# A change to a kernel

A Trainium2 kernel in Tile for eight cores. Each change is traced through the code before it is run; then its result is given, and at the end why.

## The inputs

From the reference program:

~~~python
kernel_name = 'mk_seq_postln_d1_jaxref_r8_7c0e26'
_drawn_inputs = setup_float32
def setup_float32(seed: int=0):
    np.random.seed(seed)
    _w = jnp.asarray
    def _L0_attn_setup():
        import jax, jax.numpy as jnp
        import numpy as np
        B, T, D = (1, 256, 512)
        H, G = (32, 8)
        HD = D // H
        REP = H // G
        KV_DIM = 2 * HD * G
        key = jax.random.key(0)
        k0, k1, k2, k3 = jax.random.split(key, 4)
        x = jax.random.normal(k0, (B, T, D), dtype=jnp.float32)
        Wq = jax.random.normal(k1, (D, D), dtype=jnp.float32) * 0.02
        Wkv = jax.random.normal(k2, (D, KV_DIM), dtype=jnp.float32) * 0.02
        Wo = jax.random.normal(k3, (D, D), dtype=jnp.float32) * 0.02
        bo = jnp.zeros((D,), dtype=jnp.float32)
        return {'x': x, 'Wq': Wq, 'Wkv': Wkv, 'Wo': Wo, 'bo': bo}
    _L0_attn_in = _L0_attn_setup()
    def _L0_ffn_setup():
        import jax, jax.numpy as jnp
        import numpy as np
        B_, S, D_IN, D_OUT = (4, 256, 512, 512)
        N, RANK, ALPHA = (8, 16, 32)
        SCALE = ALPHA / RANK
        key = jax.random.key(0)
        kx, ka, kb, kw, kbias = jax.random.split(key, 5)
        x = jax.random.normal(kx, (B_, S, D_IN), dtype=jnp.float32)
        lora_A = jax.random.normal(ka, (N, RANK, D_IN), dtype=jnp.float32) * (1.0 / np.sqrt(D_IN))
        lora_B = jax.random.normal(kb, (N, D_OUT, RANK), dtype=jnp.float32) * (1.0 / np.sqrt(RANK))
        W = jax.random.normal(kw, (D_OUT, D_IN), dtype=jnp.float32) * (1.0 / np.sqrt(D_IN))
        bias = jax.random.normal(kbias, (D_OUT,), dtype=jnp.float32) * 0.01
        lora_weights = jnp.full((N,), 1.0 / N, dtype=jnp.float32)
        return {'x': x, 'lora_A': lora_A, 'lora_B': lora_B, 'W': W, 'bias': bias, 'lora_weights': lora_weights}
    _L0_ffn_in = _L0_ffn_setup()
    _d = {'L0_attn_x': _L0_attn_in['x'], 'L0_attn_Wq': _L0_attn_in['Wq'], 'L0_attn_Wkv': _L0_attn_in['Wkv'], 'L0_attn_Wo': _L0_attn_in['Wo'], 'L0_attn_bo': _L0_attn_in['bo'], 'L0_ffn_lora_A': _L0_ffn_in['lora_A'], 'L0_ffn_lora_B': _L0_ffn_in['lora_B'], 'L0_ffn_W': _L0_ffn_in['W'], 'L0_ffn_bias': _L0_ffn_in['bias'], 'L0_ffn_lora_weights': _L0_ffn_in['lora_weights']}
    _x0 = _d['L0_attn_x']
    _d['L0_attn_x'] = jax.random.normal(jax.random.fold_in(jax.random.key(0), 1), (1, 1024, 512), dtype=_x0.dtype)
    del _x0
    return _d
def setup_float32(seed=0):
    import zlib
    import numpy as np
    out = dict(_drawn_inputs(seed))
    spreads = {'L0_attn_bo': (0.0, 0.1), 'L0_ffn_lora_weights': (0.125, 0.2)}
    factors = {'L0_attn_Wq': 8.0, 'L0_attn_Wkv': 3.362, 'L0_attn_Wo': 3.759, 'L0_ffn_bias': 8.0}
    for name, (base, spread) in spreads.items():
        noise = np.random.default_rng([zlib.crc32(name.encode()), seed]).standard_normal(out[name].shape)
        drawn = base * np.exp(spread * noise) if base else spread * noise
        out[name] = jnp.asarray(drawn.astype(out[name].dtype))
    for name, factor in factors.items():
        out[name] = (out[name] * factor).astype(out[name].dtype)
    return out
def setup_inputs():
    return {k: jnp.asarray(v).astype(jnp.bfloat16) for k, v in setup_float32(0).items()}
~~~

## The kernel

This version passes the check below.

~~~python
import contextlib
import math
import numpy as np
import ml_dtypes
import concourse.bass as bass
import concourse.tile as tile
from concourse import mybir
from concourse.libnrt import PhysicalAddress, get_dma_mask_from_physical, logical_to_physical_core_id
BF = mybir.dt.bfloat16
F32 = mybir.dt.float32
U32 = mybir.dt.uint32
ACT = mybir.ActivationFunctionType
ALU = mybir.AluOpType
ENG = mybir.EngineType
AX = mybir.AxisListType
EPS = 1e-5
def input_shard_spec():
    return {
        "L0_ffn_W": ("hbm", ("core_a", "core_b")),
        "L0_ffn_lora_A": (None, None, ("core_a", "core_b")),
        "L0_ffn_lora_B": (None, "hbm", None),
    }
def kernel(tc, ins, outs):
    nc = tc.nc
    x = ins["L0_attn_x"]
    wq, wkv, wo, bo = ins["L0_attn_Wq"], ins["L0_attn_Wkv"], ins["L0_attn_Wo"], ins["L0_attn_bo"]
    la, lb, w, bias, lw = (ins["L0_ffn_lora_A"], ins["L0_ffn_lora_B"], ins["L0_ffn_W"],
                           ins["L0_ffn_bias"], ins["L0_ffn_lora_weights"])
    out = outs[0]
    k_, i_ = np.arange(128)[:, None], np.arange(16)[None, :]
    tab_np = np.zeros((8, 128, 22), np.float32)
    for c in range(8):
        tab_np[c, :, :16] = k_ <= 8 * i_ + c
        tab_np[c, :, 16] = (np.arange(128) // 16) % 2 == 0
        tab_np[c, :, 17] = (np.arange(128) // 16) % 2 == 1
        tab_np[c, :, 18 + c % 2] = 1
        if c // 4 == c % 2:
            tab_np[c, :, 20 + c // 2 % 2] = 1
    tab_d = nc.inline_tensor(tab_np.astype(ml_dtypes.bfloat16), name="tab")
    cap_np = np.where(np.arange(512) <= 8 * np.arange(64)[None, :, None] + np.arange(8)[:, None, None], 3e38, -3e38)
    cap_d = nc.inline_tensor(cap_np.astype(ml_dtypes.bfloat16), name="cap")
    gm_d = nc.inline_tensor((np.arange(128)[:, None] // 16 == np.arange(8)).astype(np.float32), name="gm")
    with (
        tc.sbuf_pool(name="const", bufs=1) as cp,
        tc.sbuf_pool(name="xr", bufs=3) as xp,
        tc.sbuf_pool(name="pp", bufs=6) as pp,
        tc.sbuf_pool(name="wk", bufs=2) as wk,
        tc.psum_pool(name="pS", bufs=1) as pS,
        tc.psum_pool(name="pacc", bufs=1) as pacc,
        tc.psum_pool(name="pj", bufs=2) as pj,
        contextlib.ExitStack() as stack,
        tc.manual_schedule(engines={ENG.PE, ENG.Activation, ENG.DVE, ENG.Pool, ENG.SP}),
    ):
        xs = cp.tile([128, 512], BF, name="xs")
        tab = cp.tile([128, 22], BF, name="tab")
        wq_s = cp.tile([128, 4, 512], BF, name="wq_s")
        wkv_s = cp.tile([128, 4, 256], BF, name="wkv_s")
        xa = cp.tile([128, 4, 512], BF, name="xa")
        xo = cp.tile([128, 512], BF, name="xo")
        wo_s = cp.tile([128, 4, 512], BF, name="wo_s")
        w_s = cp.tile([128, 2, 128], BF, name="w_s")
        la_s = cp.tile([128, 128], BF, name="la_s")
        lb_s = cp.tile([128, 2, 8, 16], BF, name="lb_s")
        lw_s = cp.tile([128, 8], BF, name="lw_s")
        bo_s = cp.tile([1, 512], BF, name="bo_s")
        bias_s = cp.tile([1, 512], BF, name="bias_s")
        xr = x[0].rearrange("(kb p) d -> p kb d", p=128)
        xi = x[0].rearrange("(i c) d -> i c d", c=8)
        wq_r = wq.rearrange("(kt p) n -> p kt n", p=128)
        nc.scalar.dma_start(out=wq_s[:, 0:2], in_=wq_r[:, 0:2])
        nc.scalar.dma_start(out=xa[:, 0, :], in_=xr[:, 0, :])
        nc.scalar.preload_act_table_set("natural_log_exp_and_others")
        pid = nc.sync.partition_id()
        nc.sync.dma_start(out=xs[:].unsqueeze(1), in_=xi[:, bass.ds(pid, 1), :])
        nc.sync.dma_start(out=wq_s[:, 2:4], in_=wq_r[:, 2:4])
        nc.sync.dma_start(out=wkv_s[:], in_=wkv.rearrange("(kt p) n -> p kt n", p=128))
        nc.sync.dma_start(out=tab[:].unsqueeze(1), in_=tab_d.rearrange("c k i -> k c i")[:, bass.ds(pid, 1), :])
        nc.sync.dma_start(out=xa[:, 1, :], in_=xr[:, 1, :])
        nc.sync.dma_start(out=xa[:, 2:4, :], in_=xr[:, 2:4, :])
        nc.sync.dma_start(out=xo[:].unsqueeze(1), in_=xr[:, bass.ds(4 + pid // 2, 1), :])
        for ob in range(2):
            nc.sync.dma_start(out=lb_s[:, ob], in_=lb.rearrange("n (ob o) r -> o ob n r", o=128)[:, ob])
        nc.sync.dma_start(out=lw_s[:], in_=lw[:].unsqueeze(0).to_broadcast([128, 8]))
        nc.sync.dma_start(out=la_s[:], in_=la.rearrange("n r d -> (n r) d"))
        nc.sync.dma_start(out=w_s[:], in_=w.rearrange("(ob p) n -> p ob n", p=128))
        wo_v = wo.rearrange("(g r d) n -> r g d n", g=8, r=4)
        for r in range(4):
            nc.sync.dma_start(out=wo_s[:, r, :], in_=wo_v[r])
        nc.sync.dma_start(out=bo_s[:], in_=bo[:].unsqueeze(0))
        nc.sync.dma_start(out=bias_s[:], in_=bias[:].unsqueeze(0))
        zero = cp.tile([128, 512], BF, name="zero")
        vp = cp.tile([128, 8, 8, 32], BF, name="vp")
        oz = cp.tile([128, 2, 32], BF, name="oz")
        row1 = cp.tile([1, 128], BF, name="row1")
        epst = cp.tile([128, 1], F32, name="epst")
        mhalf = cp.tile([64, 1], F32, name="mhalf")
        ocol = cp.tile([128, 2], BF, name="ocol")
        ident = cp.tile([128, 128], BF, name="ident")
        osq = cp.tile([128, 64], BF, name="osq")
        share = cp.tile([128, 384], BF, name="share")
        shares = cp.tile([128, 8, 384], BF, name="shares")
        every = [cp.tile([64, 7, 512], BF, name=f"every{h}") for h in range(2)]
        nc.vector.memset(zero[:], 0.0)
        nc.vector.memset(vp[:].rearrange("p a b c -> p (a b c)").bitcast(U32), 0)
        nc.vector.memset(oz[:], 0.0)
        for e in range(2):
            nc.vector.memset(oz[:, e, 16 * e : 16 * e + 16], 1.0)
        nc.gpsimd.memset(ident[:], 1.0)
        nc.gpsimd.affine_select(out=ident[:], in_=ident[:], compare_op=ALU.is_equal, fill=0.0, base=0,
                                pattern=[[-1, 128]], channel_multiplier=1)
        nc.vector.memset(row1[:], 1.0)
        nc.gpsimd.memset(epst[:], EPS)
        nc.gpsimd.memset(mhalf[:], -0.5)
        nc.vector.memset(ocol[:, 0:1], 1.0 / 512)
        nc.vector.memset(ocol[:, 1:2], -1.0 / 512)
        nc.vector.memset(osq[:], 1.0 / 512)
        cap = cp.tile([64, 512], BF, name="cap")
        gm = cp.tile([128, 8], F32, name="gm")
        nc.sync.dma_start(out=cap[:].unsqueeze(1), in_=cap_d.rearrange("c i k -> i c k")[:, bass.ds(pid, 1), :])
        nc.sync.dma_start(out=gm[:], in_=gm_d[:, :])
        ones = cp.tile([128, 1], BF, name="ones")
        nc.gpsimd.memset(ones[:], 1.0)
        for h in range(2):
            nc.gpsimd.memset(every[h][:].rearrange("p a b -> p (a b)").bitcast(U32), 0)
        S = [pS.tile([128, 3 - s, 512], F32, name=f"S{s}") for s in range(2)]
        acc = pacc.tile([128, 2, 4, 64], F32, name="acc")
        def warm(k):
            for _ in range(k):
                nc.tensor.matmul(acc[:].rearrange("p e r i -> p (e r i)"), lhsT=zero[:, 0:128], rhs=zero[:], start=True, stop=True)
        warm(6)
        xTs = {}
        def transpose_block(key, src, evac, bank=None):
            if bank is None:
                ps = pj.tile([128, 4, 128], BF, name="tp", tag="pj")
            else:
                ps = bank.bitcast(BF)[:, 0:512].rearrange("p (t i) -> p t i", t=4)
            for t in range(4):
                nc.tensor.transpose(ps[:, t, :], src[:, 128 * t : 128 * t + 128], ident[:])
            dst = cp.tile([128, 4, 128], BF, name="xsT") if key == "own" else xp.tile([128, 4, 128], BF, name="xT")
            evac(dst[:], ps[:])
            xTs[key] = dst
        def dve_copy(o, i):
            nc.vector.tensor_copy(o, i)
        def act_copy(o, i):
            nc.scalar.copy(o, i)
        kT = cp.tile([128, 4, 128], BF, name="kT")
        wqr = cp.tile([128, 4, 4, 128], BF, name="wqr")
        wkc = cp.tile([128, 4, 128], BF, name="wkc")
        evod = cp.tile([128, 6], F32, name="evod")
        qT = [cp.tile([128, 4, 128], BF, name=f"qT{p}") for p in range(2)]
        wk_v = wkv_s[:].rearrange("p kt (g two d) -> p kt two g d", g=8, two=2)
        def project_T(kb, bank=None):
            transpose_block(kb, xo[:] if kb == "share" else xa[:, kb, :], dve_copy, bank)
        def values(kbs):
            return vp[:, kbs].rearrange("p m (j e) (x d) -> p m j (e x) d", e=2, d=16)[:, :, :, 0::3, :]
        def project_KV(kb, bank=None):
            if bank is None:
                ps = pj.tile([128, 2, 128], F32, name="kvps", tag="pj")
            else:
                ps = bank[:, 0:256].rearrange("p (a k) -> p a k", a=2)
            for t in range(4):
                nc.tensor.matmul(ps[:, 0, :], lhsT=wkc[:, t, :], rhs=xTs[kb][:, t, :], start=(t == 0), stop=(t == 3),
                                 skip_group_check=True)
            for t in range(4):
                nc.tensor.matmul(ps[:, 1, :], lhsT=xTs[kb][:, t, :], rhs=wk_v[:, t, 1], start=False, stop=(t == 3),
                                 skip_group_check=True)
            if kb == "share":
                kpart = wk.tile([128, 128], F32, name="kpart")
                nc.vector.tensor_scalar(kpart[:], ps[:, 0, :], evod[:, 2:3], None, op0=ALU.mult)
                nc.vector.scalar_tensor_tensor(share[:, 0:128], ps[:, 1, :], evod[:, 3:4], kpart[:], op0=ALU.mult, op1=ALU.add)
                return
            nc.vector.tensor_copy(kT[:, kb, :], ps[:, 0, :])
            nc.vector.tensor_copy(values(slice(kb, kb + 1))[:, 0], ps[:, 1, :].rearrange("p (j e d) -> p j e d", j=4, e=2))
        def project_Q(h, banks=None):
            hs = slice(64 * h, 64 * h + 64)
            for k in range(2):
                bank = banks[k] if banks else pj.tile([128, 512], F32, name="qps", tag="pj")[:]
                qps = bank[:, 0:128].rearrange("p (r i) -> p r i", r=2)
                for r in range(2):
                    for t in range(4):
                        nc.tensor.matmul(qps[:, r], lhsT=wqr[:, t, 2 * k + r, :], rhs=xTs["own"][:, t, hs],
                                         start=(t == 0), stop=(t == 3))
                for e in range(2):
                    o = qT[e][:, 2 * k : 2 * k + 2, hs]
                    if h == 0 and k == 0:
                        nc.scalar.activation(o, qps, ACT.Copy, scale=evod[:, e : e + 1])
                    else:
                        nc.vector.tensor_scalar(o, qps, evod[:, e : e + 1], None, op0=ALU.mult)
        def units(h, *blocks):
            res = []
            for kbs in blocks:
                for j in range(4):
                    parts, col = [], 0
                    for kb in kbs:
                        wi = 64 - max(0, 16 * kb - 64 * h)
                        parts.append((kb, col, wi))
                        col += 8 * wi
                    res.append((h, j, parts, col))
            return res
        rest = units(0, (0,), (1,), (2, 3))
        batches = []
        for later in (units(1, (0,), (1,), (2,), (4,), (5,), (6, 7), (3,)), None):
            while rest:
                k = 1 if len(batches) == 1 else 3 - len(batches) % 2
                batches.append(rest[:k])
                rest = rest[k:]
            if later:
                NA, rest = len(batches), later
        P_of = {}
        def runs(n):
            b = batches[n]
            cuts = [k for k in range(len(b)) if k == 0 or b[k][2] != b[k - 1][2]] + [len(b)]
            return [(a, z - a, b[a][0], b[a][2], b[a][3]) for a, z in zip(cuts, cuts[1:])]
        def keys(kb):
            return kT[:, kb, :] if kb < 4 else shares[:, 2 * (kb - 4), 0:128]
        def spread_values():
            v = shares[:].rearrange("p (m two) f -> p m two f", two=2)[:, :, 1, 0:128]
            for m in range(4):
                nc.vector.tensor_copy(values(slice(4 + m, 5 + m))[:, 0], v[:, m].rearrange("p (j e d) -> p j e d", j=4, e=2))
        def matmuls(n):
            res = []
            for e in range(2):
                for k in range(2):
                    for b, (h, j, parts, width) in enumerate(batches[n]):
                        if k < len(parts):
                            kb, col, wi = parts[k]
                            res.append((b, h, j, e, k, kb, col + 4 * e * wi, wi))
            return res
        def scores(n):
            for b, h, j, e, k, kb, col, wi in matmuls(n):
                nc.tensor.matmul(S[n % 2][:, b, col : col + 4 * wi].rearrange("p (r i) -> p r i", r=4),
                                 lhsT=keys(kb)[32 * j : 32 * j + 32],
                                 rhs=qT[e][32 * j : 32 * j + 32, :, 64 * h + 64 - wi : 64 * h + 64],
                                 start=(e == 0 and k == 0), stop=True, skip_group_check=True)
        def exps(n):
            P = P_of[n] = pp.tile([128, 3, 512], BF, name="P")
            spans = []
            for b, nb, h, parts, width in runs(n):
                if spans and spans[-1][2] == width:
                    spans[-1][1] += nb
                else:
                    spans.append([b, nb, width])
            for b, nb, width in spans:
                nc.scalar.activation(P[:, b : b + nb, 0:width], S[n % 2][:, b : b + nb, 0:width], ACT.Exp, scale=0.25)
        def masks(n):
            for b, nb, h, parts, width in runs(n):
                for kb, col, wi in parts:
                    if kb // 4 == h:
                        P = P_of[n][:, b : b + nb, col : col + 8 * wi].rearrange("p b (g i) -> p b g i", g=8)[:, :, :, 0:16]
                        eng = nc.gpsimd if kb % 4 < 2 else nc.vector
                        eng.tensor_tensor(P, P, tab[:, 0:16].unsqueeze(1).unsqueeze(1).to_broadcast([128, nb, 8, 16]),
                                          op=ALU.mult)
        where = [(n, b) for n, batch in enumerate(batches) for b in range(len(batch))]
        rows = [[(n, b, batches[n][b]) for n, b in where[k : k + 4]] for k in range(0, len(where), 4)]
        def weigh(row):
            parts = rows[row][0][2][2]
            h = rows[row][0][2][0]
            for e in range(2):
                for kb, col, wi in parts:
                    for a in range(2):
                        for n, b, (_, j, _, _) in rows[row]:
                            nc.tensor.matmul(acc[32 * j : 32 * j + 32, a, :, 64 - wi : 64],
                                             lhsT=oz[:, e, :] if a else vp[:, kb, 2 * j + e, :],
                                             rhs=P_of[n][:, b, col + 4 * e * wi : col + 4 * e * wi + 4 * wi].rearrange(
                                                 "p (r i) -> p r i", r=4),
                                             start=(kb == 0 and e == 0 and a == 0), stop=(row == len(rows) - 1),
                                             skip_group_check=True)
        def spin(k):
            for _ in range(k):
                nc.tensor.matmul(S[0][:, 2, :], lhsT=zero[:, 0:128], rhs=zero[:], start=True, stop=True)
        lw2 = cp.tile([128, 8], F32, name="lw2")
        lbs = cp.tile([128, 2, 128], BF, name="lbs")
        idf = cp.tile([128, 2, 128], BF, name="idf")
        bsT = cp.tile([128, 256], BF, name="bsT")
        wsum = cp.tile([128, 4], F32, name="wsum")
        woc = cp.tile([128, 4, 512], BF, name="woc")
        bsum = cp.tile([1, 1], F32, name="bsum")
        boc = cp.tile([1, 512], BF, name="boc")
        nmr = cp.tile([1, 2, 128], BF, name="nmr")
        def scale_lora():
            nc.gpsimd.tensor_scalar(lw2[:], lw_s[:], 2.0, None, op0=ALU.mult)
            for ob in range(2):
                nc.gpsimd.tensor_scalar(idf[:, ob, :], ident[:], evod[:, 4 + ob : 5 + ob], None, op0=ALU.mult)
                nc.gpsimd.tensor_tensor(lbs[:, ob].rearrange("p (n r) -> p n r", n=8), lb_s[:, ob],
                                        lw2[:].unsqueeze(2).to_broadcast([128, 8, 16]), op=ALU.mult)
        def center_wo(r):
            nc.vector.tensor_scalar(woc[:, r, :], wo_s[:, r, :], 1.0 / 512, 0.0, op0=ALU.mult, op1=ALU.add,
                                    accum_out=wsum[:, r : r + 1])
            nc.vector.tensor_scalar(woc[:, r, :], wo_s[:, r, :], wsum[:, r : r + 1], None, op0=ALU.subtract)
        def center_bo():
            nc.vector.tensor_scalar(boc[:], bo_s[:], 1.0 / 512, 0.0, op0=ALU.mult, op1=ALU.add, accum_out=bsum[:])
            nc.vector.tensor_scalar(boc[:], bo_s[:], bsum[:], None, op0=ALU.subtract)
        def lora_T():
            bps = pj.tile([128, 2, 128], BF, name="bps", tag="pj")
            for ob in range(2):
                nc.tensor.transpose(bps[:, ob, :], lbs[:, ob, :], ident[:])
            nc.vector.tensor_copy(bsT[:], bps[:].rearrange("p a b -> p (a b)"))
        def ffn_weight():
            wps = pj.tile([128, 256], F32, name="wps", tag="pj")
            nc.tensor.matmul(wps[:], lhsT=la_s[:], rhs=bsT[:], start=True, stop=False, skip_group_check=True)
            for ob in range(2):
                o = wps[:, 128 * ob : 128 * ob + 128]
                nc.tensor.matmul(o, lhsT=w_s[:, ob, :], rhs=ident[:], start=False, stop=False, skip_group_check=True)
                nc.tensor.matmul(o, lhsT=ident[:], rhs=idf[:, ob, :], start=False, stop=True, skip_group_check=True)
            nc.vector.tensor_copy(share[:, 128:384], wps[:])
        def exchange():
            sem = cc.sems[2]
            inc = cc.remote_dma_broadcast_einops(shares[:], share[:], remote_sem=sem, repeat="R p f -> S p R f")
            cc.wait_inc(sem, inc, acquire=[shares[:]])
        def own_mean():
            mps = pj.tile([1, 128], F32, name="mps", tag="pj")
            for t in range(4):
                nc.tensor.matmul(mps[:], lhsT=ocol[:, 1:2], rhs=xTs["own"][:, t, :], start=(t == 0), stop=(t == 3))
            nc.vector.tensor_copy(nmr[:, 0, :], mps[:])
            nc.vector.tensor_tensor(nmr[:, 1, :], mps[:], nmr[:, 0, :], op=ALU.subtract)
        T = [dict(mine=cp.tile([64, 512], BF, name=f"mine{h}")) for h in range(2)]
        def spare(rows=128):
            return pj.tile([rows, 512], F32, name="tail", tag="pj")[:]
        def collect(h):
            accv = acc[:].rearrange("p a r i -> p a (r i)")
            if h == 0:
                T[0]["sums"] = wk.tile([128, 2, 256], F32, name="sums")
                nc.vector.tensor_copy(T[0]["sums"][:], accv)
                T[0]["sums"] = T[0]["sums"][:]
            else:
                T[1]["sums"] = accv
        def normalise(h):
            sums = T[h]["sums"]
            lnl = wk.tile([128, 256], F32, name="lnl")
            rec = T[h]["rec"] = wk.tile([128, 256], F32, name="rec")
            ctxT = T[h]["ctxT"] = wk.tile([128, 4, 64], BF, name="ctxT")
            nc.scalar.activation(lnl[:], sums[:, 1], ACT.Ln)
            nc.scalar.activation(rec[:], lnl[:], ACT.Exp, scale=-1.0)
            nc.vector.tensor_tensor(ctxT[:].rearrange("p r i -> p (r i)"), sums[:, 0], rec[:], op=ALU.mult)
        def y_at(h, t):
            yp = T[h]["yp"]
            return yp[0][:, 64 * t : 64 * t + 64] if len(yp) == 1 else yp[t // 2][:, 64 * (t % 2) : 64 * (t % 2) + 64]
        def y_start(h, banks=None):
            hs = slice(64 * h, 64 * h + 64)
            T[h]["yp"] = banks or [spare()]
            for t in range(4):
                nc.tensor.matmul(y_at(h, t), lhsT=ident[:], rhs=xTs["own"][:, t, hs], start=(t == 0 or t == 2 and len(T[h]["yp"]) == 2),
                                 stop=False, skip_group_check=True)
            for t in range(4):
                nc.tensor.matmul(y_at(h, t), lhsT=boc[:, 128 * t : 128 * t + 128], rhs=row1[:, 0:64], start=False, stop=False,
                                 skip_group_check=True)
                for a in range(2):
                    nc.tensor.matmul(y_at(h, t), lhsT=row1[:], rhs=nmr[:, a, hs], start=False, stop=False, skip_group_check=True)
        def y_finish(h):
            ctxT, yp = T[h]["ctxT"], T[h]["yp"]
            yT = T[h]["yT"] = wk.tile([128, 256], BF, name="yT")
            sq = T[h]["sq"] = wk.tile([128, 256], BF, name="sq")
            for t in range(4):
                for r in range(4):
                    nc.tensor.matmul(y_at(h, t), lhsT=woc[:, r, 128 * t : 128 * t + 128], rhs=ctxT[:, r, :],
                                     start=False, stop=(r == 3), skip_group_check=True)
            if len(yp) == 1:
                nc.vector.tensor_copy(yT[:], yp[0][:, 0:256])
                nc.vector.tensor_tensor(sq[:], yT[:], yT[:], op=ALU.mult)
            else:
                nc.vector.tensor_copy(yT[:, 0:128], yp[0][:, 0:128])
                nc.vector.tensor_tensor(sq[:, 0:128], yT[:, 0:128], yT[:, 0:128], op=ALU.mult)
                nc.scalar.copy(yT[:, 128:256], yp[1][:, 0:128])
                nc.scalar.activation(sq[:, 128:256], yp[1][:, 0:128], ACT.Square)
        def variance(h, ts=range(4), bank=None):
            sq = T[h]["sq"]
            if ts[0] == 0:
                T[h]["vps"] = spare(64) if bank is None else bank[0:64]
            ps = T[h]["vps"]
            for t in ts:
                nc.tensor.matmul(ps[:, 0:64], lhsT=osq[:], rhs=sq[:, 64 * t : 64 * t + 64], start=(t == 0),
                                 stop=(t == 3), skip_group_check=True)
                nc.tensor.matmul(ps[:, 64:65], lhsT=sq[:, 64 * t : 64 * t + 64], rhs=ocol[:, 0:1], start=False,
                                 stop=(t == 3), skip_group_check=True)
        def variance_rest(h):
            ps = T[h]["vps"]
            lnr = wk.tile([1, 64], F32, name="lnr")
            stdr = T[h]["stdr"] = wk.tile([1, 64], BF, name="stdr")
            eps2 = T[h]["eps2"] = wk.tile([64, 1], F32, name="eps2")
            nc.scalar.activation(lnr[:], ps[0:1, 0:64], ACT.Ln, bias=epst[0:1])
            nc.scalar.activation(stdr[:], lnr[:], ACT.Exp, scale=0.5)
            nc.vector.tensor_scalar(eps2[:], ps[0:64, 64:65], EPS, EPS, op0=ALU.add, op1=ALU.mult)
        def z_on(h, *banks):
            T[h]["z"] = [(512 * k // len(banks), 512 // len(banks), bank[0:64, 0 : 512 // len(banks)]) for k, bank in enumerate(banks)]
        def ffn_main(h, parts=(0,), ts=range(4)):
            yT = T[h]["yT"]
            for lo, n, z in [T[h]["z"][p] for p in parts]:
                for t in ts:
                    nc.tensor.matmul(z, lhsT=yT[:, 64 * t : 64 * t + 64],
                                     rhs=shares[:, 2 * t + lo // 256 : 2 * t + (lo + n) // 256, 128:384], start=(t == 0),
                                     stop=False, skip_group_check=True)
        def ffn_bias(h, parts=(0,)):
            for lo, n, z in [T[h]["z"][p] for p in parts]:
                nc.tensor.matmul(z, lhsT=T[h]["stdr"][:], rhs=bias_s[:, lo : lo + n], start=False, stop=True,
                                 skip_group_check=True)
        def final_stats(h):
            z = T[h]["z"]
            st2 = wk.tile([64, len(z), 6], F32, name=f"st2{len(z)}")
            mv2 = T[h]["mv2"] = wk.tile([64, 2], F32, name="mv2")
            for k, (_, _, zk) in enumerate(z):
                nc.vector.bn_stats(st2[:, k], zk)
            nc.vector.bn_aggr(mv2[:], st2[:])
        def final(h):
            mv2, mine = T[h]["mv2"], T[h]["mine"]
            z = T[h]["z"]
            rs2 = wk.tile([64, 1], F32, name="rs2")
            v2 = wk.tile([64, 1], F32, name="v2")
            if h == 0:
                nc.vector.tensor_scalar(v2[:], mv2[:, 1:2], T[h]["eps2"][:], None, op0=ALU.add)
                nc.gpsimd.tensor_tensor(rs2[:], v2[:], mhalf[:], op=ALU.pow)
            else:
                nc.scalar.activation(v2[:], mv2[:, 1:2], ACT.Ln, bias=T[h]["eps2"][:])
                nc.scalar.activation(rs2[:], v2[:], ACT.Exp, scale=-0.5)
            if len(z) == 2:
                zc = wk.tile([64, 256], F32, name="zc")
                nc.vector.tensor_scalar(zc[:], z[1][2], mv2[:, 0:1], None, op0=ALU.subtract)
                nc.scalar.activation(mine[:, 256:512], zc[:], ACT.Copy, scale=rs2[:])
            lo, n, zk = z[0]
            nc.vector.tensor_scalar(mine[:, 0:n], zk, mv2[:, 0:1], rs2[:], op0=ALU.subtract, op1=ALU.mult)
        def check_sums(h):
            rec = T[h]["rec"]
            junk = wk.tile([128, 256], BF, name="junk")
            cnt = wk.tile([128, 2], F32, name="cnt")
            fit = T[h]["fit"] = wk.tile([128, 2], BF, name="fit")
            nc.vector.tensor_scalar(junk[:], rec[:], math.exp(-60), 0.0, op0=ALU.is_ge, op1=ALU.add, accum_out=cnt[:, 0:1])
            nc.vector.tensor_scalar(junk[:], rec[:], math.exp(60), 0.0, op0=ALU.is_le, op1=ALU.add, accum_out=cnt[:, 1:2])
            nc.vector.tensor_copy(fit[:], cnt[:])
        def count_sums(h):
            ps = T[h]["fits"] = spare(1)[:, 0:2]
            nc.tensor.matmul(ps, lhsT=ones[:], rhs=T[h]["fit"][:], start=True, stop=True)
        def flag_sums(h):
            junk = wk.tile([1, 2], F32, name="junk2")
            cnt = wk.tile([1, 1], F32, name="cntf")
            flag = T[h]["flag"] = wk.tile([1, 1], mybir.dt.int32, name="flag")
            nc.vector.tensor_scalar(junk[:], T[h]["fits"], 1.0, 0.0, op0=ALU.mult, op1=ALU.add, accum_out=cnt[:])
            nc.vector.tensor_scalar(flag[:], cnt[:], 65535.5, None, op0=ALU.is_lt)
        def with_max(h):
            engines = (ENG.PE, ENG.Activation, ENG.DVE, ENG.Pool, ENG.SP)
            unfit = nc.values_load(T[h]["flag"][0:1, 0:1], engines=engines, min_val=0, max_val=1,
                                   skip_runtime_bounds_check_because="the result of a comparison, 0 or 1")
            hs = slice(64 * h, 64 * h + 64)
            nh = 1 + h
            with tc.If(unfit != 0, preferred_fallthrough_block=False, name=f"max{h}"):
                qs = wk.tile([128, 4, 64], BF, name="fq")
                qz = wk.tile([128, 64], BF, name="fz")
                ss = wk.tile([64, 2, 512], F32, name="fs")
                mx = wk.tile([64, 1], F32, name="fm")
                pb = wk.tile([64, 2, 4, 128], BF, name="fp")
                pT = wk.tile([128, 2, 4, 64], BF, name="fpT")
                rl = wk.tile([64, 1], F32, name="fr")
                v2 = wk.tile([64, 32], F32, name="fv")
                cq = wk.tile([64, 4, 128], BF, name="fc")
                sp, tp, bank = S[0][0:64, 0, :], S[1][:, 0, :], S[0][:, 1, :]
                tb = tp.bitcast(BF)[:, 0:512].rearrange("p (a b i) -> p a b i", a=2, b=4)
                nc.vector.tensor_tensor(qs[:], qT[0][:, :, hs], qT[1][:, :, hs], op=ALU.add)
                with tc.For_i(0, 32, name=f"head{h}") as hd:
                    g, r = hd // 4, hd % 4
                    nc.vector.tensor_scalar(qz[:].unsqueeze(1), qs[:, bass.ds(r, 1), :], gm[:, bass.ds(g, 1)], None, op0=ALU.mult)
                    for a in range(nh):
                        rhs = kT[:] if a == 0 else shares[:].rearrange("p (m two) f -> p m two f", two=2)[:, :, 0, 0:128]
                        nc.tensor.matmul(sp, lhsT=qz[:], rhs=rhs, start=True, stop=True)
                        if a == h:
                            nc.vector.tensor_tensor(ss[:, a], sp, cap[:], op=ALU.min)
                        else:
                            nc.vector.tensor_copy(ss[:, a], sp)
                    nc.vector.tensor_reduce(mx[:], ss[:, 0:nh].rearrange("p a k -> p (a k)"), axis=AX.X, op=ALU.max)
                    nc.vector.tensor_scalar(mx[:], mx[:], -0.25, None, op0=ALU.mult)
                    nc.scalar.activation(pb[:, 0:nh].rearrange("p a b k -> p (a b k)"),
                                         ss[:, 0:nh].rearrange("p a k -> p (a k)"), ACT.Exp, scale=0.25, bias=mx[:])
                    for a in range(nh):
                        for b in range(4):
                            nc.tensor.transpose(tb[:, a, b, :], pb[:, a, b, :], ident[0:64, 0:64])
                    nc.vector.tensor_copy(pT[:, 0:nh], tb[:, 0:nh])
                    o = tp[0:64, 256:304]
                    for kb in range(4 * nh):
                        nc.tensor.matmul(o[:, 0:32].unsqueeze(1), lhsT=pT[:, kb // 4, kb % 4, :], rhs=vp[:, kb, bass.ds(g, 1), :],
                                         start=(kb == 0), stop=False, skip_group_check=True)
                        nc.tensor.matmul(o[:, 32:48], lhsT=pT[:, kb // 4, kb % 4, :], rhs=oz[:, 0, 0:16],
                                         start=False, stop=(kb == 4 * nh - 1), skip_group_check=True)
                    nc.vector.reciprocal(rl[:], o[:, 32:33])
                    nc.vector.tensor_scalar(v2[:], o[:, 0:32], rl[:], None, op0=ALU.mult)
                    nc.vector.tensor_tensor(cq[:, bass.ds(r, 1), bass.ds(16 * g, 16)], v2[:, 0:16].unsqueeze(1),
                                            v2[:, 16:32].unsqueeze(1), op=ALU.add)
                ctxT = T[h]["ctxT"] = wk.tile([128, 4, 64], BF, name="ctxT")
                cps = tp.bitcast(BF)[:, 0:256].rearrange("p (r i) -> p r i", r=4)
                for r in range(4):
                    nc.tensor.transpose(cps[:, r, :], cq[:, r, :], ident[0:64, 0:64])
                nc.vector.tensor_copy(ctxT[:], cps)
                y_start(h, [bank])
                y_finish(h)
                variance(h, range(4), tp)
                variance_rest(h)
                z_on(h, sp)
                ffn_main(h)
                ffn_bias(h)
                final_stats(h)
                final(h)
        ov = out[0].rearrange("(h i c) d -> h i c d", h=2, c=8)
        def send(h, cc):
            mine, got, recv = T[h]["mine"], every[h], cc.sems[h]
            for arm in tc.SwitchCoreId([ENG.Pool]):
                rank = arm.logical % 8
                base = arm.logical - rank
                def route(r):
                    src = logical_to_physical_core_id(base + r, arm.node_id_4)
                    dst = logical_to_physical_core_id(base, arm.node_id_4)
                    return PhysicalAddress.from_phys(dst, node_id=arm.pa.node_id), get_dma_mask_from_physical(src, dst)
                if rank == 0:
                    cc.wait_entry_barrier(synchronizes=[every[0][:], every[1][:]])
                    cc.wait_inc(recv, sum(route(r)[1].bit_count() for r in range(1, 8)), acquire=[got[:]])
                else:
                    to, mask = route(rank)
                    cc.remote_dma(got[:, rank - 1, :], mine[:], remote_sem=recv, pid=to.pnc,
                                  routing_id=to.rid, dma_engine_mask=mask)
            nc.sync.dma_start(out=ov[h, :, 0, :], in_=mine[:])
            nc.sync.dma_start(out=ov[h, :, 1:8, :], in_=got[:])
        wq_v = wq_s[:].rearrange("p kt (g r d) -> p kt r g d", g=8, r=4)
        def arrange_q(ks):
            for r in range(4):
                nc.vector.tensor_copy(wqr[:, ks, r].rearrange("p kt (g d) -> p kt g d", g=8), wq_v[:, ks, r])
        N = len(batches)
        arrange_q(slice(0, 2))
        project_T(0)
        transpose_block("own", xs, act_copy)
        arrange_q(slice(2, 4))
        nc.vector.tensor_copy(wkc[:].rearrange("p kt (g d) -> p kt g d", g=8), wk_v[:, :, 0])
        nc.vector.tensor_copy(evod[:], tab[:, 16:22])
        warm(2)
        project_Q(0, [S[0][:, 0, :], S[1][:, 0, :]])
        project_KV(0)
        warm(1)
        scores(0)
        scores(1)
        project_T(1)
        project_T(2)
        project_KV(1)
        project_T(3)
        cc = stack.enter_context(
            tc.collective(replica_groups=[list(range(8))], shared_outs=[every[0][:], every[1][:], shares[:]], sems=3))
        behind = {
            8: [lambda: normalise(0)],
            13: [lambda: variance_rest(0)],
        }
        before = {
            0: [lambda: project_KV(2)],
            2: [lambda: project_Q(1)],
            3: [lambda: project_T("share"), lambda: lora_T()],
            4: [lambda: project_KV("share"), lambda: ffn_weight()],
            5: [lambda: own_mean()],
        }
        after = {
            1: [lambda: scale_lora(), lambda: project_KV(3)],
            4: [lambda: exchange()],
            5: [lambda: center_bo()],
            6: [lambda: center_wo(0)],
            7: [lambda: center_wo(1)],
            8: [lambda: center_wo(2), lambda: center_wo(3)],
            9: [lambda: spread_values(), lambda: y_start(0)],
            10: [lambda: check_sums(0)],
            11: [lambda: y_finish(0), lambda: count_sums(0), lambda: flag_sums(0)],
            12: [lambda: variance(0)],
            13: [lambda: z_on(0, spare()), lambda: ffn_main(0)],
            14: [lambda: ffn_bias(0), lambda: final_stats(0), lambda: final(0)],
            16: [lambda: y_start(1, [S[1][:, 0, :], S[1][:, 1, :]])],
        }
        weighed = {3: [0], 5: [1], 6: [2], 8: [3], 10: [4], 11: [5], 13: [6], 14: [7], 16: [8]}
        for n in range(N):
            exps(n)
            for f in behind.get(n, []):
                f()
            if 1 <= n < N - 1:
                scores(n + 1)
            if n >= 1:
                masks(n - 1)
            for f in before.get(n, []):
                f()
            for row in weighed.get(n, []):
                weigh(row)
                if row == 2:
                    collect(0)
            for f in after.get(n, []):
                f()
        with_max(0)
        send(0, cc)
        masks(N - 1)
        weigh(9)
        collect(1)
        normalise(1)
        spin(4)
        check_sums(1)
        y_finish(1)
        z_on(1, S[0][:, 0, :], spare())
        ffn_main(1, [0], [0, 1])
        variance(1, [0, 1])
        ffn_main(1, [0], [2, 3])
        variance(1, [2, 3])
        variance_rest(1)
        ffn_main(1, [1], [0, 1])
        ffn_bias(1, [0])
        ffn_main(1, [1], [2, 3])
        ffn_bias(1, [1])
        final_stats(1)
        count_sums(1)
        final(1)
        flag_sums(1)
        with_max(1)
        send(1, cc)
~~~

## The check

Each version is built for the chip and then run in the instruction-level simulator with its race detector on. The run must end, and the outputs must be finite and agree with the reference within bounds. A version can fail by a data race, a semaphore race, a deadlock, NaN or inf, wrong values, a read of memory that it has not written, or a refusal by the build. The simulator fills memory that was never written with NaN and refuses most reads of bytes that still belong to an earlier tile. Tile gives a tile its slot at its first write; tiles of one tag take their slots in the order in which the code first writes them, while other ready work may be reordered; a deadlock over slots is found when the kernel is built. The race detector takes semaphore waits and drains, with what follows from them, as order. Queue order serves between TensorE's matmuls and transposes, except in the row-tile case below; on another engine it does not order a compute instruction's write after an earlier compute instruction's read, whatever the distance. It also counts as data races, when nothing orders them, two engines on one PSUM bank and 32-partition quadrant, reads included; two matmuls from different row tiles of one tiling mode into one bank and quadrant; and two Pool instructions in which different Q7 cores both read or both write the same 16 partitions, the cores being counted from each operand's start partition. A wait on an engine's compute instruction covers its earlier compute instructions. Most reads of SBUF or PSUM bytes last written under another tensor's name are refused, padding included.

## Change 1, to the kernel above

~~~diff
--- before.py
+++ after.py
@@ -43,11 +43,11 @@
     with (
         tc.sbuf_pool(name="const", bufs=1) as cp,
         tc.sbuf_pool(name="xr", bufs=3) as xp,
-        tc.sbuf_pool(name="pp", bufs=6) as pp,
+        tc.sbuf_pool(name="pp", bufs=8) as pp,
         tc.sbuf_pool(name="wk", bufs=2) as wk,
         tc.psum_pool(name="pS", bufs=1) as pS,
         tc.psum_pool(name="pacc", bufs=1) as pacc,
-        tc.psum_pool(name="pj", bufs=2) as pj,
+        tc.psum_pool(name="pj", bufs=1) as pj,
         contextlib.ExitStack() as stack,
         tc.manual_schedule(engines={ENG.PE, ENG.Activation, ENG.DVE, ENG.Pool, ENG.SP}),
     ):
@@ -122,7 +122,13 @@
         nc.gpsimd.memset(ones[:], 1.0)
         for h in range(2):
             nc.gpsimd.memset(every[h][:].rearrange("p a b -> p (a b)").bitcast(U32), 0)
-        S = [pS.tile([128, 3 - s, 512], F32, name=f"S{s}") for s in range(2)]
+        S = [pS.tile([128, 2, 512], F32, name=f"S{s}") for s in range(3)]
+        turn = [0]
+        def spare():
+            turn[0] += 1
+            if turn[0] % 2 == 0 and turn[0] < 17:
+                return S[2][:, 0, :]
+            return pj.tile([128, 512], F32, name="spare", tag="pj")[:]
         acc = pacc.tile([128, 2, 4, 64], F32, name="acc")
         def warm(k):
             for _ in range(k):
@@ -130,10 +136,7 @@
         warm(6)
         xTs = {}
         def transpose_block(key, src, evac, bank=None):
-            if bank is None:
-                ps = pj.tile([128, 4, 128], BF, name="tp", tag="pj")
-            else:
-                ps = bank.bitcast(BF)[:, 0:512].rearrange("p (t i) -> p t i", t=4)
+            ps = (spare() if bank is None else bank).bitcast(BF)[:, 0:512].rearrange("p (t i) -> p t i", t=4)
             for t in range(4):
                 nc.tensor.transpose(ps[:, t, :], src[:, 128 * t : 128 * t + 128], ident[:])
             dst = cp.tile([128, 4, 128], BF, name="xsT") if key == "own" else xp.tile([128, 4, 128], BF, name="xT")
@@ -154,10 +157,7 @@
         def values(kbs):
             return vp[:, kbs].rearrange("p m (j e) (x d) -> p m j (e x) d", e=2, d=16)[:, :, :, 0::3, :]
         def project_KV(kb, bank=None):
-            if bank is None:
-                ps = pj.tile([128, 2, 128], F32, name="kvps", tag="pj")
-            else:
-                ps = bank[:, 0:256].rearrange("p (a k) -> p a k", a=2)
+            ps = (spare() if bank is None else bank)[:, 0:256].rearrange("p (a k) -> p a k", a=2)
             for t in range(4):
                 nc.tensor.matmul(ps[:, 0, :], lhsT=wkc[:, t, :], rhs=xTs[kb][:, t, :], start=(t == 0), stop=(t == 3),
                                  skip_group_check=True)
@@ -174,7 +174,7 @@
         def project_Q(h, banks=None):
             hs = slice(64 * h, 64 * h + 64)
             for k in range(2):
-                bank = banks[k] if banks else pj.tile([128, 512], F32, name="qps", tag="pj")[:]
+                bank = banks[k] if banks else spare()
                 qps = bank[:, 0:128].rearrange("p (r i) -> p r i", r=2)
                 for r in range(2):
                     for t in range(4):
@@ -197,15 +197,11 @@
                         col += 8 * wi
                     res.append((h, j, parts, col))
             return res
-        rest = units(0, (0,), (1,), (2, 3))
-        batches = []
-        for later in (units(1, (0,), (1,), (2,), (4,), (5,), (6, 7), (3,)), None):
-            while rest:
-                k = 1 if len(batches) == 1 else 3 - len(batches) % 2
-                batches.append(rest[:k])
-                rest = rest[k:]
-            if later:
-                NA, rest = len(batches), later
+        every_unit = units(0, (0,), (1,), (2, 3)) + units(1, (0,), (1,), (2,), (4,), (5,), (6, 7), (3,))
+        batches = [every_unit[k : k + 2] for k in range(0, len(every_unit), 2)]
+        NA = 6
+        def pair(n):
+            return n % 2 if n < NA else n % 3
         P_of = {}
         def runs(n):
             b = batches[n]
@@ -228,12 +224,12 @@
             return res
         def scores(n):
             for b, h, j, e, k, kb, col, wi in matmuls(n):
-                nc.tensor.matmul(S[n % 2][:, b, col : col + 4 * wi].rearrange("p (r i) -> p r i", r=4),
+                nc.tensor.matmul(S[pair(n)][:, b, col : col + 4 * wi].rearrange("p (r i) -> p r i", r=4),
                                  lhsT=keys(kb)[32 * j : 32 * j + 32],
                                  rhs=qT[e][32 * j : 32 * j + 32, :, 64 * h + 64 - wi : 64 * h + 64],
                                  start=(e == 0 and k == 0), stop=True, skip_group_check=True)
         def exps(n):
-            P = P_of[n] = pp.tile([128, 3, 512], BF, name="P")
+            P = P_of[n] = pp.tile([128, 2, 512], BF, name="P")
             spans = []
             for b, nb, h, parts, width in runs(n):
                 if spans and spans[-1][2] == width:
@@ -241,7 +237,7 @@
                 else:
                     spans.append([b, nb, width])
             for b, nb, width in spans:
-                nc.scalar.activation(P[:, b : b + nb, 0:width], S[n % 2][:, b : b + nb, 0:width], ACT.Exp, scale=0.25)
+                nc.scalar.activation(P[:, b : b + nb, 0:width], S[pair(n)][:, b : b + nb, 0:width], ACT.Exp, scale=0.25)
         def masks(n):
             for b, nb, h, parts, width in runs(n):
                 for kb, col, wi in parts:
@@ -250,8 +246,7 @@
                         eng = nc.gpsimd if kb % 4 < 2 else nc.vector
                         eng.tensor_tensor(P, P, tab[:, 0:16].unsqueeze(1).unsqueeze(1).to_broadcast([128, nb, 8, 16]),
                                           op=ALU.mult)
-        where = [(n, b) for n, batch in enumerate(batches) for b in range(len(batch))]
-        rows = [[(n, b, batches[n][b]) for n, b in where[k : k + 4]] for k in range(0, len(where), 4)]
+        rows = [[(n, b, batches[n][b]) for n in (k, k + 1) for b in range(2)] for k in range(0, len(batches), 2)]
         def weigh(row):
             parts = rows[row][0][2][2]
             h = rows[row][0][2][0]
@@ -265,9 +260,13 @@
                                                  "p (r i) -> p r i", r=4),
                                              start=(kb == 0 and e == 0 and a == 0), stop=(row == len(rows) - 1),
                                              skip_group_check=True)
+        def keep_warm(k=1):
+            for _ in range(k):
+                nc.tensor.matmul(acc[0:32].rearrange("p a r i -> p (a r i)"), lhsT=zero[:, 0:32], rhs=zero[:],
+                                 start=False, stop=False, skip_group_check=True)
         def spin(k):
             for _ in range(k):
-                nc.tensor.matmul(S[0][:, 2, :], lhsT=zero[:, 0:128], rhs=zero[:], start=True, stop=True)
+                nc.tensor.matmul(S[0][:, 1, :], lhsT=zero[:, 0:128], rhs=zero[:], start=True, stop=True)
         lw2 = cp.tile([128, 8], F32, name="lw2")
         lbs = cp.tile([128, 2, 128], BF, name="lbs")
         idf = cp.tile([128, 2, 128], BF, name="idf")
@@ -291,31 +290,29 @@
             nc.vector.tensor_scalar(boc[:], bo_s[:], 1.0 / 512, 0.0, op0=ALU.mult, op1=ALU.add, accum_out=bsum[:])
             nc.vector.tensor_scalar(boc[:], bo_s[:], bsum[:], None, op0=ALU.subtract)
         def lora_T():
-            bps = pj.tile([128, 2, 128], BF, name="bps", tag="pj")
+            bps = spare().bitcast(BF)[:, 0:256].rearrange("p (a b) -> p a b", a=2)
             for ob in range(2):
                 nc.tensor.transpose(bps[:, ob, :], lbs[:, ob, :], ident[:])
-            nc.vector.tensor_copy(bsT[:], bps[:].rearrange("p a b -> p (a b)"))
+            nc.vector.tensor_copy(bsT[:], bps.rearrange("p a b -> p (a b)"))
         def ffn_weight():
-            wps = pj.tile([128, 256], F32, name="wps", tag="pj")
-            nc.tensor.matmul(wps[:], lhsT=la_s[:], rhs=bsT[:], start=True, stop=False, skip_group_check=True)
+            wps = spare()[:, 0:256]
+            nc.tensor.matmul(wps, lhsT=la_s[:], rhs=bsT[:], start=True, stop=False, skip_group_check=True)
             for ob in range(2):
                 o = wps[:, 128 * ob : 128 * ob + 128]
                 nc.tensor.matmul(o, lhsT=w_s[:, ob, :], rhs=ident[:], start=False, stop=False, skip_group_check=True)
                 nc.tensor.matmul(o, lhsT=ident[:], rhs=idf[:, ob, :], start=False, stop=True, skip_group_check=True)
-            nc.vector.tensor_copy(share[:, 128:384], wps[:])
+            nc.vector.tensor_copy(share[:, 128:384], wps)
         def exchange():
             sem = cc.sems[2]
             inc = cc.remote_dma_broadcast_einops(shares[:], share[:], remote_sem=sem, repeat="R p f -> S p R f")
             cc.wait_inc(sem, inc, acquire=[shares[:]])
         def own_mean():
-            mps = pj.tile([1, 128], F32, name="mps", tag="pj")
+            mps = spare()[0:1, 0:128]
             for t in range(4):
-                nc.tensor.matmul(mps[:], lhsT=ocol[:, 1:2], rhs=xTs["own"][:, t, :], start=(t == 0), stop=(t == 3))
-            nc.vector.tensor_copy(nmr[:, 0, :], mps[:])
-            nc.vector.tensor_tensor(nmr[:, 1, :], mps[:], nmr[:, 0, :], op=ALU.subtract)
+                nc.tensor.matmul(mps, lhsT=ocol[:, 1:2], rhs=xTs["own"][:, t, :], start=(t == 0), stop=(t == 3))
+            nc.vector.tensor_copy(nmr[:, 0, :], mps)
+            nc.vector.tensor_tensor(nmr[:, 1, :], mps, nmr[:, 0, :], op=ALU.subtract)
         T = [dict(mine=cp.tile([64, 512], BF, name=f"mine{h}")) for h in range(2)]
-        def spare(rows=128):
-            return pj.tile([rows, 512], F32, name="tail", tag="pj")[:]
         def collect(h):
             accv = acc[:].rearrange("p a r i -> p a (r i)")
             if h == 0:
@@ -365,7 +362,7 @@
         def variance(h, ts=range(4), bank=None):
             sq = T[h]["sq"]
             if ts[0] == 0:
-                T[h]["vps"] = spare(64) if bank is None else bank[0:64]
+                T[h]["vps"] = spare()[0:64] if bank is None else bank[0:64]
             ps = T[h]["vps"]
             for t in ts:
                 nc.tensor.matmul(ps[:, 0:64], lhsT=osq[:], rhs=sq[:, 64 * t : 64 * t + 64], start=(t == 0),
@@ -426,7 +423,7 @@
             nc.vector.tensor_scalar(junk[:], rec[:], math.exp(60), 0.0, op0=ALU.is_le, op1=ALU.add, accum_out=cnt[:, 1:2])
             nc.vector.tensor_copy(fit[:], cnt[:])
         def count_sums(h):
-            ps = T[h]["fits"] = spare(1)[:, 0:2]
+            ps = T[h]["fits"] = spare()[0:1, 0:2]
             nc.tensor.matmul(ps, lhsT=ones[:], rhs=T[h]["fit"][:], start=True, stop=True)
         def flag_sums(h):
             junk = wk.tile([1, 2], F32, name="junk2")
@@ -538,45 +535,51 @@
         cc = stack.enter_context(
             tc.collective(replica_groups=[list(range(8))], shared_outs=[every[0][:], every[1][:], shares[:]], sems=3))
         behind = {
-            8: [lambda: normalise(0)],
+            9: [lambda: normalise(0)],
             13: [lambda: variance_rest(0)],
         }
         before = {
             0: [lambda: project_KV(2)],
+            1: [lambda: project_KV(3)],
             2: [lambda: project_Q(1)],
             3: [lambda: project_T("share"), lambda: lora_T()],
             4: [lambda: project_KV("share"), lambda: ffn_weight()],
             5: [lambda: own_mean()],
+            8: [lambda: y_start(0)],
         }
         after = {
-            1: [lambda: scale_lora(), lambda: project_KV(3)],
+            1: [lambda: scale_lora()],
+            3: [lambda: center_wo(0)],
             4: [lambda: exchange()],
-            5: [lambda: center_bo()],
-            6: [lambda: center_wo(0)],
-            7: [lambda: center_wo(1)],
-            8: [lambda: center_wo(2), lambda: center_wo(3)],
-            9: [lambda: spread_values(), lambda: y_start(0)],
-            10: [lambda: check_sums(0)],
-            11: [lambda: y_finish(0), lambda: count_sums(0), lambda: flag_sums(0)],
-            12: [lambda: variance(0)],
+            5: [lambda: center_wo(1), lambda: center_bo()],
+            6: [lambda: center_wo(2)],
+            7: [lambda: center_wo(3)],
+            9: [lambda: spread_values()],
+            10: [lambda: y_finish(0)],
+            11: [lambda: variance(0), lambda: check_sums(0)],
+            12: [lambda: count_sums(0), lambda: flag_sums(0)],
             13: [lambda: z_on(0, spare()), lambda: ffn_main(0)],
-            14: [lambda: ffn_bias(0), lambda: final_stats(0), lambda: final(0)],
-            16: [lambda: y_start(1, [S[1][:, 0, :], S[1][:, 1, :]])],
+            14: [lambda: ffn_bias(0), lambda: final_stats(0)],
+            15: [lambda: final(0)],
+            18: [lambda: y_start(1, [spare(), S[2][:, 0, :]])],
         }
-        weighed = {3: [0], 5: [1], 6: [2], 8: [3], 10: [4], 11: [5], 13: [6], 14: [7], 16: [8]}
+        ahead = {n: [n + 1] for n in range(1, NA)}
+        ahead[NA] = [NA + 1, NA + 2]
+        ahead.update({n: [n + 2] for n in range(NA + 1, N - 2)})
+        weighed = {3: 0, 5: 1, 7: 2, 9: 3, 11: 4, 13: 5, 15: 6, 17: 7, 18: 8}
         for n in range(N):
             exps(n)
             for f in behind.get(n, []):
                 f()
-            if 1 <= n < N - 1:
-                scores(n + 1)
+            for m in ahead.get(n, []):
+                scores(m)
             if n >= 1:
                 masks(n - 1)
             for f in before.get(n, []):
                 f()
-            for row in weighed.get(n, []):
-                weigh(row)
-                if row == 2:
+            if n in weighed:
+                weigh(weighed[n])
+                if weighed[n] == 2:
                     collect(0)
             for f in after.get(n, []):
                 f()
@@ -589,9 +592,9 @@
         spin(4)
         check_sums(1)
         y_finish(1)
-        z_on(1, S[0][:, 0, :], spare())
+        z_on(1, S[0][:, 0, :], S[1][:, 0, :])
         ffn_main(1, [0], [0, 1])
-        variance(1, [0, 1])
+        variance(1, [0, 1], S[2][:, 1, :])
         ffn_main(1, [0], [2, 3])
         variance(1, [2, 3])
         variance_rest(1)
~~~

### Trace

1. The diff in order.
 - Pools: `pp` 6 to 8 slots of `P`; `pj` 2 banks to 1.
 - `S`: 3+2 banks become three tiles of 2 banks. A new `spare()` counts calls in `turn` and returns `S[2][:, 0, :]` or a `pj` tile.
 - `transpose_block`, `project_KV`, `project_Q`, `lora_T`, `ffn_weight`, `own_mean`, `variance` and `count_sums` take their bank from `spare()`.
 - Batches are always pairs. `pair(n)` picks the S tile; `P` becomes `[128, 2, 512]`; rows are built from two batches.
 - `keep_warm` is new; `spin` moves to `S[0][:, 1, :]`.
 - The tables `behind`, `before`, `after`, `ahead` and `weighed` move work between trips.
 - Tail: `z_on(1, S[0], S[1])`, and `variance(1, [0, 1], S[2][:, 1, :])`.

2. Space. PSUM: `S` 6 banks, `acc` 2·4·64·4 = 2048 bytes, so 1 bank, `pj` 1: 8 of 8. SBUF: `P` was 6·3·1024 = 18432 bytes and is now 8·2·1024 = 16384. Both fit.

3. Batches. `units(0, ...)` gives 12 units, `units(1, ...)` 28, in all 40, so N = 20 batches and 10 rows. `NA = 6` matches 12/2. Each row of four units comes from one block, so `rows[row][0][2][2]` describes all four. `weighed` covers rows 0..8 and `weigh(9)` comes after the loop. `keep_warm` is never called.

4. Do the S tiles clash between batches? Scores 0 and 1 are issued first. Trips 1..5 issue 2..6, trip 6 issues 7 and 8, trip 7 issues 9, and trip 17 issues 19. Batch 6 goes to S[0], whose last user is batch 4, read by `exps(4)`. Batch 7 goes to S[1], read last by `exps(5)`. Batch 8 goes to S[2], used until then by `spare()` only. A middle trip: at 10, batch 12 goes to S[0], read by `exps(9)`. Last: batch 19 goes to S[1] at trip 17, read before by `exps(16)`. Each reader precedes its overwriter in the code, so Tile can set a wait. No clash.

5. Counting `spare()` calls, since parity decides the bank. `project_T(0)` 1, own 2, `project_KV(0)` 3, `project_T(1)` 4, `project_T(2)` 5, `project_KV(1)` 6, `project_T(3)` 7, `project_KV(2)` 8, `project_KV(3)` 9, `project_Q(1)` 10 and 11, share transpose 12, `lora_T` 13, share KV 14, `ffn_weight` 15, `own_mean` 16. Even calls, the last being 16 at trip 5, use S[2] bank 0; `scores(8)` is issued at trip 6. The limit `turn[0] < 17` fits that. From 17 on every call is a `pj` tile: `y_start(0)` 17 at trip 8, `variance(0)` 18 at trip 11, `count_sums(0)` 19 at trip 12, `z_on(0, spare())` 20 at trip 13, `y_start(1)` 21 at trip 18, `count_sums(1)` 22.

6. With one `pj` slot, each tile's last reader must be able to run before the next tile's first write. Tiles 1 to 15 on `pj` are evacuated inside the function that fills them. Tile 17 is written by `y_start(0)` at trip 8 and read by `y_finish(0)` at trip 10, before tile 18 at trip 11; this holds.

7. Is tile 18 done before tile 19 is written? Tile 18 is `T[0]["vps"]`, written by `variance(0)` at trip 11 (`11: [lambda: variance(0), lambda: check_sums(0)]`). Its readers are in `variance_rest(0)`: `nc.scalar.activation(lnr[:], ps[0:1, 0:64], ACT.Ln, ...)` and `nc.vector.tensor_scalar(eps2[:], ps[0:64, 64:65], ...)`. That sits in `behind` under 13. Tile 19 is first written at trip 12 by `nc.tensor.matmul(ps, lhsT=ones[:], rhs=T[h]["fit"][:], ...)`. So the only slot is asked for at trip 12 while two readers of its present owner come at trip 13.

8. Could those readers run ahead of the matmul? The Ln on ScalarE follows `exps(13)`, whose scores were issued at trip 11, so ScalarE alone could reach it. On VectorE, trip 12 has `flag_sums(0)`, whose first instruction reads `T[h]["fits"]`, tile 19. It precedes `eps2` in code order, and `tc.manual_schedule` names DVE among its engines. The manual schedule keeps the written order on its engines, so it would not let `eps2` overtake. The cycle: the `count_sums` matmul waits for tile 18's release, the release waits for `eps2`, `eps2` stands behind `flag_sums`, and `flag_sums` waits for that matmul.

9. Does anything break the cycle? Nothing else releases tile 18: `bank` is None in `variance(0)`, and call 18 cannot get S[2] because 18 is not below 17. In the earlier kernel `count_sums(0)` stood at trip 11, before `variance(0)` at 12, and there were two slots. Only reordering of `eps2` before `flag_sums` under the manual schedule would avoid it, and the code order gives no ground for that.

10. Remaining places, briefly. Tile 20 follows `flag_sums(0)` and `variance_rest(0)`. Tile 21 is held through `with_max(0)`, which passes its own banks and calls no `spare()`; tile 22 comes after `y_finish(1)`. `y_start(1)` uses S[2] bank 0 at trip 18, after `exps(17)` read it. `z_on(1, ...)` takes S[0] and S[1] bank 0 after `exps(18)` and `exps(19)`. `weigh(2)` at 7 follows `masks(5)` at 6, and `collect(0)` precedes `weigh(3)` at 9. `woc` is complete by trip 7 and `boc`, `nmr` by 5, before their readers at 10 and 8. Spread values at 9 precede `weigh(6)` at 15. These hold.

11. Weighing: banks, batches and S turns are consistent. The one fault is tile 19 asking for the sole `pj` slot before tile 18's readers, with VectorE order closing the loop. It does not depend on timing and is met when slots are assigned. The forecast is a deadlock found at the build.

Verdict before the run: it deadlocks (chance of passing: 6 in 100).

### Result

The version deadlocked.

~~~text
concourse.bass_interp.DeadlockException: Deadlock detected!
Tile spare_659 (needed by I-660, InstMatmult from kernel.py::427) is waiting for a slot of tag 'pj' of pool 'pj' (bufs=1); all of that tag's slots are held by spare_638.
If the tiles on a line above must be live at the same time, raise bufs= for their tag or give some of them another tag.
Core 0, ins I-664, InstTensorScalarPtr from kernel.py::432 deadlocked waiting for instruction I-660, InstMatmult from kernel.py::427 to complete in instruction I-664
Core 0, ins I-665, InstTensorScalarPtr from kernel.py::433 deadlocked waiting for instruction I-664, InstTensorScalarPtr from kernel.py::432 to complete in instruction I-665
Core 0, ins I-673, InstTensorScalarPtr from kernel.py::379 deadlocked waiting for instruction I-665, InstTensorScalarPtr from kernel.py::433 to start in instruction I-673
Core 0, ins I-674, InstMatmult from kernel.py::227 deadlocked waiting for instruction I-660, InstMatmult from kernel.py::427 to start in instruction I-674
Core 0, ins I-675, InstMatmult from kernel.py::227 deadlocked waiting for instruction I-674, InstMatmult from kernel.py::227 to start in instruction I-675
Core 0, ins I-676, InstMatmult from kernel.py::227 deadlocked waiting for instruction I-674, InstMatmult from kernel.py::227 to start in instruction I-676
Core 0, ins I-677, InstMatmult from kernel.py::227 deadlocked waiting for instruction I-675, InstMatmult from
~~~

## Trying a fix

Step 8 found this cycle: spare_659, wanted by matmul I-660 (`count_sums`), waits for spare_638, the variance tile; I-673 (`eps2`) stands behind I-665 and I-664 (`flag_sums`), which wait for I-660. Both calls must follow `variance_rest(0)`; trip 13, before `z_on`, supplies that. The message is cut.

~~~diff
--- before.py
+++ after.py
@@ -558,6 +558,5 @@
             10: [lambda: y_finish(0)],
             11: [lambda: variance(0), lambda: check_sums(0)],
-            12: [lambda: count_sums(0), lambda: flag_sums(0)],
-            13: [lambda: z_on(0, spare()), lambda: ffn_main(0)],
+            13: [lambda: count_sums(0), lambda: flag_sums(0), lambda: z_on(0, spare()), lambda: ffn_main(0)],
             14: [lambda: ffn_bias(0), lambda: final_stats(0)],
             15: [lambda: final(0)],
~~~

At trip 13 both readers of tile 18 now precede the count matmul, and `flag_sums(0)` reads tile 19 before `ffn_main(0)` first writes tile 20. The `spare()` calls keep numbers 18 to 22, so bank parity and PSUM space are unchanged. Tile 20 ends with `final(0)` at trip 15, before tile 21 at trip 18. What remains is a race or wrong value that the deadlock hid; the S turns and weighing rows recount cleanly. Chance of passing: 88 in 100.

The patched version passed the check.

The pass confirms that the cycle is gone and that it hid no fault this check finds; the patched version was not run on a chip. The patch cures the fault, keeps the single slot, and puts the count and flag one trip later. Not so: "Both calls must follow `variance_rest(0)`". The first kernel counts at 11, before its variance at 12, and in that order too one slot would do for these two tiles, since `flag_sums(0)` reads the count before the variance is written. Moving `variance_rest(0)` to `behind` 12 should also serve, untested.

## Why change 1 failed

A tile's slot in Tile is free only after the tile's last reader, and the written order on VectorE was kept, so with `bufs=1` no reader of a tile may stand behind an instruction that depends on the next. Before the change, two slots and the count ahead of the variance protected these lines. The build stops while the instructions are being ordered, so no program exists and nothing reaches a chip.

The trace in hindsight. The forecast of a deadlock was right. Steps 5, 7 and 8 decided it, and they hold: a recount of the `spare()` calls gives 16 at `own_mean()`, 18 at `variance(0)` and 19 at `count_sums(0)`.

Step 9 left open whether `eps2` might be moved ahead of `flag_sums(0)`; the message settles this, since I-673 waits for I-665 to start. The pass of the patched version agrees with step 10, which found nothing else at fault.

To carry over. When a change cuts a tag to one slot and moves work between loop trips, list that tag's tiles in order of first write and check that no reader of a tile has to wait, through its data or through the kept order of an engine, for an instruction that depends on the next tile.
